# A change to a kernel

A Trainium2 kernel in raw Bass. Each change is traced through the code before it is run; then its result is given, and at the end why.

## The inputs

The reference program's inputs, by name, type and shape:

~~~text
x: float32 [3125, 256]
src: int32 [53125]
dst: int32 [53125]
edge_weight1: float32 [53125, 1]
node_vec1: float32 [3125, 1]
L0_gnn_att_w1: float32 [513, 256]
L0_gnn_att_b1: float32 [256]
L0_gnn_att_w2: float32 [256, 1]
L0_gnn_att_b2: float32 [1]
L0_gnn_mlp_w1: float32 [256, 256]
L0_gnn_mlp_b1: float32 [256]
L0_gnn_mlp_w2: float32 [256, 256]
L0_gnn_mlp_b2: float32 [256]
~~~

## The kernel

This version passes the check below. Parts that the changes do not touch are left out, as marked.

~~~python
import concourse.bass as bass
from concourse import mybir
from contextlib import ExitStack
def hyperbolic_gnn_layer(nc, x, src, dst, dist, att_w1, att_b1, att_w2, att_b2,
                         mlp_w1, mlp_b1, mlp_w2, mlp_b2, out):
    fp32 = mybir.dt.float32
    bf16 = mybir.dt.bfloat16
    i32 = mybir.dt.int32
    ALU = mybir.AluOpType
    ACT = mybir.ActivationFunctionType
    AX = mybir.AxisListType
    N, D = x.shape
    E = src.shape[0]
    P = 128
    NP = 125
    NB = N // NP
    EC = E // NP
    PAIR = 2 * P
    TG = 16
    PG = TG // 2
    LAG = 12
    NPAIR = (E + NB * (PAIR - 1)) // PAIR
    NG = -(-NPAIR // PG)
    assert NB * NP == N and EC * NP == E and NG % 2 == 1
    NPAIR = NG * PG
    J = 2 * NPAIR
    EPS = 1e-7
    SELF_MAX = -1.0000001
    MAGIC = 12582912.0
    NQ = -(-NB // 4)
    CHAIN = 11
    CHAIN_A = 6
    SC = 19
    MOVED = 160
    HOT = 4
    assert MOVED % HOT == 0
    SCATTERS = (EC - MOVED) // SC
    SC_LEFT = EC - MOVED - SCATTERS * SC
    LOW = 64
    WORD = 4096
    assert N < WORD
    ROOT50 = 50.0 ** 0.5
    sorted_dram = nc.dram_tensor("sorted_edges", (P * J, 2), fp32).ap()
    node_dram = nc.dram_tensor("node_rows", (N, 2 * D), fp32).ap()
    ctx = ExitStack()
    with ctx:
        def sb(name, shape, dt=fp32):
            return ctx.enter_context(nc.sbuf_tensor(name, shape, dt))
        def pb(name, shape, dt=fp32):
            return ctx.enter_context(nc.psum_tensor(name, shape, dt))
        def sem(name):
            return ctx.enter_context(nc.semaphore(name))
        parts = [sb(f"node_part{k}", [P, NB, 2 * D], bf16) for k in range(3)]
        sums = sb("sums", [P, NB, D])
        gathered = sb("gathered", [P, PG, 2, 2 * D])
        tangents = sb("tangents", [P, 2, TG, D])
        recs = sb("recs", [P, J + 6, 4])
        dist_parts = sb("dist_parts", [P, J + 6, 3], bf16)
        onehot = sb("onehot", [P, 2 * TG, P], bf16)
        onehot_t = sb("onehot_t", [P, 2, 2, P], bf16)
        weighted = sb("weighted", [P, 2, 2, P])
# ... lines 62 to 70 left out
        before = sb("before", [P, P])
# ... lines 72 to 78 left out
        neg0 = sb("neg0", [P, 2, 2])
        mink = sb("mink", [P, TG])
        xy = sb("xy", [P, 2, TG])
        uu = sb("uu", [P, 2, TG])
        logit = sb("logit", [P, 2, TG])
        wt = [sb(f"wt{k}", [P, TG]) for k in range(13)]
        weight = sb("weight", [P, 2, TG])
        small = sb("small", [P, 24, NB])
        counts = sb("counts", [P, NB])
# ... lines 88 to 91 left out
        def col(k):
            return sort[0:NP, k * EC:(k + 1) * EC]
# ... lines 94 to 111 left out
        tile_hot = flat_recs[:, J:J + HOT * J // 2].bitcast(bf16).rearrange("p (a j) -> p a j", a=HOT)
        slot_hot = onehot[:, 0:HOT, :]
        slot_val = onehot[:, HOT:7 * HOT, :].rearrange("p (a k) m -> p a k m", a=HOT)
        raw = sort[:, 0:2 * J].rearrange("p (j c) -> p j c", c=2)
        word = sort[:, 2 * J:3 * J]
# ... lines 117 to 123 left out
        hT = hidden[:, :, :, :].rearrange("p a i d -> p a (i d)")
        spare = onehot[:, :, :].rearrange("p t n -> p (t n)").bitcast(fp32)
        pf, rest = (spare[:, 2 * k * D:2 * (k + 1) * D].rearrange("p (a d) -> p a d", a=2) for k in range(2))
        w1c = spare[:, 4 * D:5 * D]
        b1row = spare[:, 5 * D:6 * D]
        w1c_parts = onehot[:, :, :].rearrange("p t n -> p (t n)")[:, 12 * D:15 * D].rearrange("p (k d) -> p k d", k=3)
        rest_d = hidden[:, :, :, :].rearrange("p a k d -> p (a k d)")[:, 0:J + 6]
        pair_iota = sb("pair_iota", [1, NPAIR])
        pair_acc = sb("pair_acc", [1, NPAIR])
        slot_idx = sb("slot_idx", [P, 2, SC], i32)
        slot_rec = sb("slot_rec", [P, 2, SC, 2])
        def quad_buffers(k):
            flat = parts[1][:, :, :].rearrange("p b d -> p (b d)").bitcast(fp32)
            return [flat[:, i * 1024:(i + 1) * 1024].rearrange("p (c n) -> p c n", c=2)
                    for i in range(2 * k, 2 * k + 2)]
        sumT, hidT = quad_buffers(0), quad_buffers(1)
        self_tangents = parts[0][0:NP, :, :].rearrange("p b d -> p (b d)").bitcast(fp32) \
            .rearrange("p (b d) -> p b d", d=D)
        mw1, mw2 = (parts[2][:, 4 * k:4 * k + 2, :].rearrange("p b d -> p (b d)").bitcast(fp32)
                    .rearrange("p (c d) -> p c d", c=2)[:, :, 0:D] for k in range(2))
        def quad(q):
            return range(4 * q, min(NB, 4 * q + 4))
        CHUNKS = (range(0, 10), range(10, 18), range(18, NB))
        def order(chunk):
            return [b for even in chunk[::2] for b in (even + 1, even) if b < chunk.stop]
        h_ps, z_ps, turn_ps, agg_ps = ([pb(f"{name}_ps{k}", [P, 2 * D]) for k in range(2)]
                                       for name in ("h", "z", "turn", "agg"))
        at_ps = [t[:, 0:P].bitcast(bf16) for t in turn_ps]
        def two(bank):
            return bank[:, :].rearrange("p (k d) -> p k d", k=2)
        s = {}
        for name in (
                "edges_in", "weights_in", "x_in", "mlp_in",
                "consts_ready", "pool_step", "pool_turn", "defaults", "w1_zeroed", "w1c_split", "table_zeros", "table_tails",
                "fill_out", "vec", "counted", "count_ps", "sort_done", "slot_filled",
                "scattered0", "scattered1", "recs_in", "tile_iota",
                "terms_ready", "hots_built", "hots_scaled", "hots_used", "recs_ready", "sort_over", "sums_zero", "base_done",
                "x_summed", "x_squared", "x_centred", "var_ready", "std_ready", "rstd_ready", "h_ready", "sq_setup", "theta_ready", "root_ready",
                "log_arg", "log_ready", "coef_ready", "ht_ps", "ht_sb", "pq_ps", "pf_ready",
                "part0", "rest_ready", "part1", "part2", "q_ready", "h_out", "q_out",
                "buckets_ready", "idx_ready", *(f"gath{j}" for j in range(PG)), "onehots", "at_ready",
                "at_copied", "expanded", "silu_done", "neg_done", "mink_done", "xy_done",
                "u_ready", "sq_done", "dot_done", "w_vec", "w_act", "weighted_ready",
                "agg_summed", "agg_added", "h_back", "x_back", "tail_agg", "self_u", "self_sq",
                "tail_ask", "tail_say", "t_ps", "t_sb", "m1_ps", "m1_sb", "m2_ps",
                "o_ready", "o_dot", "h_used", "o_sq", "y_begin", "y_scaled", "y_even", "y_ready", "y_sq", "out_ready", "out_done"):
            s[name] = sem(name)
        def wait(eng, name, value):
            if not (isinstance(value, int) and value <= 0):
                eng.wait_ge(s[name], value)
        block = ctx.enter_context(nc.Block())
        def groups(eng, body):
            for g in range(3):
                body((0, g))
            with eng.Fori(1, (NG - 1) // 2) as i:
                body((i, 1))
                body((i, 2))
        def at(g, per, plus):
            i, o = g
            return per * o + plus if isinstance(i, int) else i * (2 * per) + (per * o + plus)
        def pair(g, j, n):
            return (g[0], g[1] + (j + n) // PG), (j + n) % PG
        def there(g):
            return not (isinstance(g[0], int) and g[1] < 0)
        def pairs_left(per_pair, lag):
            for n in range(lag):
                per_pair(*pair((0, NG - 1), PG - lag, n))
        @block.sync
        def _(sp):
            for a, d in ((src, src_i), (dst, dst_i), (dist, dist_in)):
                sp.dma_start(d, a.rearrange("(p t) -> p t", p=NP)).then_inc(s["edges_in"], 16)
            sp.dma_start(xin, x.rearrange("(b l) d -> l b d", l=NP)).then_inc(s["x_in"], 16)
            for half in range(2):
                sp.dma_start(w1[:, :, half * D:(half + 1) * D],
                             att_w1[half * D:(half + 1) * D, :].rearrange("(c p) d -> p c d", p=P)) \
                    .then_inc(s["weights_in"], 16)
            for a, d in ((att_w1[2 * D:2 * D + 1, :], w1c), (att_b1[None, :], b1row),
                         (att_w2.rearrange("d o -> o d"), w2row), (mlp_b2[None, :], mb2row)):
                sp.dma_start(d[:, :], a.broadcast_to((P, D))).then_inc(s["weights_in"], 16)
            for c in range(2):
                sp.dma_start(mb1col[:, c:c + 1], mlp_b1[c * P:(c + 1) * P][:, None]).then_inc(s["weights_in"], 16)
            sp.dma_start(b2col[:, :], att_b2[None, :].broadcast_to((P, 1))).then_inc(s["weights_in"], 16)
            sp.wait_ge(s["defaults"], 1)
            sp.dma_start(sorted_dram.rearrange("(p j) c -> p (j c)", p=P),
                         flat_recs[:, 0:2 * J]).then_inc(s["fill_out"], 16)
            for k in range(3):
                sp.dma_start(parts[k][NP:P, :, 0:D],
                             flat_recs[NP:P, None, J * 3:J * 3 + D // 2].bitcast(bf16).broadcast_to((P - NP, NB, D))) \
                    .then_inc(s["table_zeros"], 16)
            sp.wait_ge(s["w1c_split"], 1)
            for k in range(3):
                sp.dma_start(parts[k][NP:P, :, D:2 * D],
                             w1c_parts[NP:P, k, None, :].broadcast_to((P - NP, NB, D))).then_inc(s["table_tails"], 16)
            rows = node_dram.rearrange("(b l) d -> l b d", l=NP)
            sp.wait_ge(s["h_ready"], NB)
            sp.dma_start(rows[:, :, 0:D], h).then_inc(s["h_out"], 16)
            sp.wait_ge(s["q_ready"], NB)
            sp.dma_start(rows[:, :, D:2 * D], xin).then_inc(s["q_out"], 16)
            for slot in range(2):
                sp.wait_ge(s[f"scattered{slot}"],
                           16 * (SC * ((SCATTERS + 1 - slot) // 2) + (SC_LEFT if SCATTERS % 2 == slot else 0)))
            sp.wait_ge(s["hots_built"], 4 * MOVED)
            sp.wait_ge(s["hots_scaled"], 4 * MOVED)
            sp.dma_start(raw.rearrange("p j c -> p (j c)"),
                         sorted_dram.rearrange("(p j) c -> p (j c)", p=P)).then_inc(s["recs_in"], 16)
            sp.wait_ge(s["expanded"], NPAIR)
            sp.wait_ge(s["u_ready"], J)
            sp.dma_start(h, rows[:, :, 0:D]).then_inc(s["h_back"], 16)
            for a, d in ((mlp_w1, mw1), (mlp_w2, mw2)):
                sp.dma_start(d, a.rearrange("(c p) d -> p c d", p=P)).then_inc(s["mlp_in"], 16)
            sp.wait_ge(s["agg_summed"], NPAIR)
            sp.wait_ge(s["sq_done"], J)
            sp.dma_start(xin, x.rearrange("(b l) d -> l b d", l=NP)).then_inc(s["x_back"], 16)
            for n, chunk in enumerate(CHUNKS):
                sp.wait_ge(s["out_ready"], n + 1)
                sp.dma_start(out[chunk.start * NP:chunk.stop * NP, :].rearrange("(b l) d -> l b d", l=NP),
                             xin[:, chunk.start:chunk.stop, :]).then_inc(s["out_done"], 16)
            sp.wait_ge(s["out_done"], 16 * len(CHUNKS))
        @block.gpsimd
        def _(pool):
            n = [0]
            def step(ins):
                n[0] += 1
                ins.then_inc(s["pool_step"], 1)
                pool.wait_ge(s["pool_step"], n[0])
            g = nc.gpsimd
            step(g.memset(recs[:, :, :], 0.0))
            pool.nop().then_inc(s["defaults"], 1)
            step(g.memset(ones[:, :], 1.0))
            step(g.affine_select(out=ident[:, :], in_=ones[:, :], compare_op=ALU.is_equal, fill=0.0, base=0,
# ... lines 254 to 260 left out
                        allow_small_or_imprecise_dtypes=True))
            step(g.tensor_copy(iota_b[:, :], iota_f[:, :]))
            pool.nop().then_inc(s["consts_ready"], 1)
            pool.wait_ge(s["weights_in"], 16 * 9)
            g.memset(w1[0:1, 0, :], 0.0).then_inc(s["w1_zeroed"], 1)
            pool.wait_ge(s["sort_done"], 1)
            pool.wait_ge(s["fill_out"], 16)
            pool.wait_ge(s["table_zeros"], 48)
            g.iota(tile_iota, pattern=[[1, J]], base=0, channel_multiplier=0,
                   allow_small_or_imprecise_dtypes=True).then_inc(s["tile_iota"], 1)
            def scatter(i, slot, first_use, count, cols=SC):
                base = i * (2 * SC) + slot * SC
                if not first_use:
                    pool.wait_ge(s[f"scattered{slot}"], count * (16 * SC))
                g.tensor_copy(slot_idx[0:NP, slot, 0:cols], row_i[:, bass.ds(base, cols)]).then_inc(s["slot_filled"], 1)
                g.tensor_copy(slot_rec[0:NP, slot, 0:cols, :], rec_src[:, bass.ds(base, cols), :]).then_inc(s["slot_filled"], 1)
                pool.wait_ge(s["slot_filled"], i * 4 + 2 * slot + 2)
                pool.nop().then_inc(s["pool_turn"], 1)
                for c in range(cols):
                    g.indirect_dma_start(sorted_dram,
                                         bass.IndirectOffsetOnAxis(ap=slot_idx[0:NP, slot, c:c + 1], axis=0),
                                         slot_rec[0:NP, slot, c, :], None).then_inc(s[f"scattered{slot}"], 16)
            steps = SCATTERS
            scatter(0, 0, True, 0)
            scatter(0, 1, True, 0)
            with pool.Fori(1, steps // 2) as i:
                scatter(i, 0, False, i)
                scatter(i, 1, False, i)
            if steps % 2:
                scatter(steps // 2, 0, False, steps // 2)
            if SC_LEFT:
                scatter(steps // 2, steps % 2, False, steps // 2, SC_LEFT)
            pool.wait_ge(s["recs_ready"], 1)
            pool.wait_ge(s["h_out"], 16)
            pool.wait_ge(s["q_out"], 16)
            pool.wait_ge(s["part2"], NB)
            pool.wait_ge(s["sq_setup"], NB)
            pool.wait_ge(s["h_used"], 1)
            dst_of = recs[:, :, 1].bitcast(i32)
            def gather(gr):
                for j in range(PG):
                    wait(pool, "expanded", at(gr, PG, j + 1 - PG))
                    wait(pool, "u_ready", at(gr, TG, 2 * j + 2 - TG))
                    g.tensor_copy(idx_now[:, j, :], dst_of[:, bass.ds(at(gr, TG, 2 * j), 2)]) \
                        .then_inc(s["idx_ready"], 1)
                    pool.wait_ge(s["idx_ready"], at(gr, PG, j + 1))
                    pool.nop().then_inc(s["pool_turn"], 1)
                    for k in range(2):
                        g.indirect_dma_start(gathered[:, j, k, :], None, node_dram,
                                             bass.IndirectOffsetOnAxis(ap=idx_now[:, j, k:k + 1], axis=0)) \
                            .then_inc(s[f"gath{j}"], 16)
            groups(pool, gather)
        @block.tensor
        def _(pe):
            t = nc.tensor
            pe.wait_ge(s["consts_ready"], 1)
            pe.wait_ge(s["counted"], 1)
            t.matmul(agg_ps[0][0:NP, 0:NB], before[0:NP, 0:NP], counts[0:NP, :], start=True, stop=True)
            t.matmul(agg_ps[1][:, 0:NB], ones[0:NP, :], counts[0:NP, :], start=True, stop=True).then_inc(s["count_ps"], 1)
            pe.wait_ge(s["weights_in"], 16 * 9)
            pe.wait_ge(s["h_ready"], NB)
            pe.wait_ge(s["w1_zeroed"], 1)
            def turn(b):
                wait(pe, "ht_sb", b - 1)
                for c in range(2):
                    last = t.transpose(turn_ps[b % 2][:, c * NP:(c + 1) * NP], h[:, b, c * P:(c + 1) * P],
                                       ident[0:NP, 0:NP])
                last.then_inc(s["ht_ps"], 1)
            def move_column(c, slot, first=False, last=False):
                pe.wait_ge(s["hots_built"], c * 4 + 4)
                pe.wait_ge(s["hots_scaled"], c * 4 + 4)
                for k in range(6):
                    ins = t.matmul(agg_ps[k // 3][:, 0:J], slot_val[0:NP, slot, k, :], tile_hot[0:NP, slot, :],
                                   start=(first and k % 3 == 0), stop=(last and k % 3 == 2))
                ins.then_inc(s["hots_used"], 1)
            turn(0)
            for b in range(NB):
                if b + 1 < NB:
                    turn(b + 1)
                pe.wait_ge(s["ht_sb"], b + 1)
                wait(pe, "pf_ready", b - 1)
                wait(pe, "q_ready", b - 1)
                for bank, half in ((z_ps, 0), (h_ps, 1)):
                    for c in range(2):
                        last = t.matmul(bank[b % 2][0:NP, 0:D], hT[:, b % 2, c * NP:(c + 1) * NP],
                                        w1[:, c, half * D:(half + 1) * D], start=(c == 0), stop=(c == 1))
                last.then_inc(s["pq_ps"], 1)
            for slot in range(HOT):
                move_column(slot, slot, first=(slot == 0))
            with pe.Fori(1, MOVED // HOT - 1) as i:
                for slot in range(HOT):
                    move_column(i * HOT + slot, slot)
            for slot in range(HOT):
                move_column(MOVED - HOT + slot, slot, last=(slot == HOT - 1))
            bucket = [t.alloc_register(f"pe_bucket{j}") for j in range(2)]
            pe.wait_ge(s["buckets_ready"], 1)
            pe.wait_ge(s["part2"], NB)
            pe.wait_ge(s["table_zeros"], 48)
            pe.wait_ge(s["table_tails"], 48)
            pe.wait_ge(s["sq_setup"], NB)
            def turn_onehots(gr, j):
                slot, ring = j % 2, (gr[1] % 2) * TG + 2 * j
                wait(pe, "onehots", at(gr, 3 * PG, 3 * j + 3))
                wait(pe, "at_copied", at(gr, PG, j - 1))
                for k in range(2):
                    last = t.transpose(at_ps[slot][:, k * P:(k + 1) * P], onehot[:, ring + k, :], ident_b[:, :])
                last.then_inc(s["at_ready"], 1)
            def load_bucket(gr, j):
                t.reg_load(bucket[j % 2], bucket_of[0:1, bass.ds(at(gr, PG, j), 1)])
            def expand(gr, j):
                slot = j % 2
                b = t.snap(bucket[slot])
                wait(pe, "at_copied", at(gr, PG, j + 1))
                wait(pe, f"gath{j}", at(gr, 32, 32))
                wait(pe, "u_ready", at(gr, TG, 2 * j - 2))
                wait(pe, "silu_done", at(gr, PG, j - 1))
                for k in range(2):
                    h_out, z_out = (bank[slot][:, k * D:(k + 1) * D] for bank in (h_ps, z_ps))
                    for part in range(3):
                        for o, half in ((h_out, 0), (z_out, 1)):
                            t.matmul(o, onehot_t[:, slot, k, :],
                                     parts[part][:, bass.ds(b, 1), half * D:(half + 1) * D],
                                     start=(part == 0), stop=(part == 2 and half == 0))
                    last = t.matmul(z_out, ident[:, :], gathered[:, j, k, D:2 * D], start=False, stop=True)
                last.then_inc(s["expanded"], 1)
            def add_up(gr, j):
                if not there(gr):
                    return
                slot, par = j % 2, gr[1] % 2
                wait(pe, "weighted_ready", at(gr, TG, 2 * j + 2))
                wait(pe, "agg_added", at(gr, PG, j + 1))
                for k in range(2):
                    last = t.matmul(agg_ps[slot][0:NP, 0:D], weighted[:, slot, k, 0:NP],
                                    tangents[:, par, 2 * j + k, :], start=(k == 0), stop=(k == 1))
                last.then_inc(s["agg_summed"], 1)
            def pe_group(gr):
                for j in range(PG):
                    expand(gr, j)
                    turn_onehots(*pair(gr, j, 2))
                    load_bucket(*pair(gr, j, 1))
                    add_up(*pair(gr, j, -LAG - 1))
            turn_onehots((0, 0), 0)
            turn_onehots((0, 0), 1)
# ... lines 404 to 407 left out
            def turn_sums(q):
                pe.wait_ge(s["tail_agg"], q + 1)
                wait(pe, "t_sb", 2 * q)
                for c in range(2):
                    for n, b in enumerate(quad(q)):
                        last = t.transpose(turn_ps[c][:, n * NP:(n + 1) * NP], sums[0:NP, b, c * P:(c + 1) * P],
                                           ident[0:NP, 0:NP])
                last.then_inc(s["t_ps"], 1)
# ... lines 416 to 435 left out
        def _(act):
# ... lines 437 to 452 left out
            for b in range(NB):
                wait(act, "x_squared", NB if b == 0 else 0)
                a.activation(xin[:, b, :], xin[:, b, :], ACT.Identity, bias=small[0:NP, 14, b:b + 1]) \
                    .then_inc(s["x_centred"], 1)
# ... lines 457 to 474 left out
            def scale_column(c, slot, first_use=False):
                if not first_use:
                    act.wait_ge(s["hots_used"], c + (1 - HOT))
                act.wait_ge(s["hots_built"], c * 4 + 1)
                for k in range(2, 6):
                    part = (*word_parts, *dist_terms)[k]
                    a.activation(slot_val[0:NP, slot, k, :], slot_hot[0:NP, slot, :], ACT.Copy,
                                 scale=part[:, bass.ds(c + (EC - MOVED), 1)]).then_inc(s["hots_scaled"], 1)
            def copy_turn(b):
                act.wait_ge(s["ht_ps"], b + 1)
                wait(act, "pq_ps", b - 1)
                a.activation(hT[:, b % 2, 0:2 * NP], turn_ps[b % 2][:, 0:2 * NP], ACT.Copy).then_inc(s["ht_sb"], 1)
            def second_part(b):
                act.wait_ge(s["rest_ready"], 2 * b + 2)
                a.activation(parts[1][0:NP, b, :].rearrange("p (a d) -> p a d", a=2), rest[0:NP, :, :], ACT.Copy) \
                    .then_inc(s["part1"], 1)
            def self_square(b):
                act.wait_ge(s["self_u"], b + 1)
                wait(act, "self_sq", b - 1)
                a.activation(square_out[0:NP, b % 2, 0:D - 1], self_u[:, b % 2, 1:D], ACT.Square,
                             accum_out=small[0:NP, 17, b:b + 1]).then_inc(s["self_sq"], 1)
# ... lines 496 to 519 left out
            def say(o, i, f, scale=1.0, cols=range(NB)):
                n_said[0] += 1
                act.wait_ge(s["tail_ask"], n_said[0])
                a.activation(small[0:NP, o, cols.start:cols.stop], small[0:NP, i, cols.start:cols.stop], f,
                             scale=scale).then_inc(s["tail_say"], 1)
# ... lines 525 to 527 left out
            def copy_turned(gr, j):
                slot = j % 2
                wait(act, "at_ready", at(gr, PG, j + 1))
                wait(act, "expanded", at(gr, PG, j - 1))
                a.activation(onehot_t[:, slot, :, :].rearrange("p k e -> p (k e)"), at_ps[slot], ACT.Copy) \
                    .then_inc(s["at_copied"], 1)
            def hidden_layer(gr, j):
                slot = j % 2
                wait(act, "expanded", at(gr, PG, j + 1))
                wait(act, "dot_done", at(gr, TG, 2 * j - 2))
                a.activation(hidden[:, slot, :, :], two(z_ps[slot]), ACT.Silu) \
                    .then_inc(s["silu_done"], 1)
            def square_tangents(gr, j):
                if not there(gr):
                    return
                par = gr[1] % 2
                for k in range(2):
                    wait(act, "u_ready", at(gr, TG, 2 * j + k + 1))
                    wait(act, "sq_done", at(gr, TG, 2 * j + k - 1))
                    a.activation(square_out[:, k, 0:D - 1], tangents[:, par, 2 * j + k, 1:D], ACT.Square,
                                 accum_out=uu[:, par, 2 * j + k:2 * j + k + 1]).then_inc(s["sq_done"], 1)
            def roots(gr):
# ... lines 550 to 558 left out
                a.preload_act_table_set("natural_log_exp_and_others")
                wait(act, "dot_done", at(gr, TG, TG))
                for n, (after, o, i, f, scale, bias) in enumerate(asks):
                    wait(act, "w_vec", at(gr, CHAIN, after))
                    if n in (1, 3):
                        wait(act, "w_act", at(gr, CHAIN_A, n))
                    a.activation(o[:, :], i if n == 4 else i[:, :], f, scale=scale, bias=bias).then_inc(s["w_act"], 1)
            def weigh_onehots(gr, j):
                if not there(gr):
                    return
                slot, par = j % 2, gr[1] % 2
                wait(act, "w_vec", at(gr, CHAIN, CHAIN))
                wait(act, "agg_summed", at(gr, PG, j - 1))
                for k in range(2):
                    a.activation(weighted[:, slot, k, 0:NP], onehot[:, par * TG + 2 * j + k, 0:NP], ACT.Copy,
                                 scale=weight[:, par, 2 * j + k:2 * j + k + 1]).then_inc(s["weighted_ready"], 1)
            def act_group(gr):
                for j in range(PG):
                    weigh_onehots(*pair(gr, j, -LAG))
                    hidden_layer(gr, j)
                    copy_turned(*pair(gr, j, 2))
                    square_tangents(*pair(gr, j, -1))
                    if j == 1:
                        roots((gr[0], gr[1] - 1))
# ... lines 583 to 587 left out
            groups(act, act_group)
            square_tangents((0, NG - 1), PG - 1)
            roots((0, NG - 1))
            pairs_left(weigh_onehots, LAG)
            def square_outs(q):
                for b in quad(q):
                    act.wait_ge(s["o_ready"], b + 1)
                    wait(act, "o_sq", b - 1)
                    a.activation(square_out[0:NP, b % 2, 0:D - 1], sums[0:NP, b, 1:D], ACT.Square,
                                 accum_out=small[0:NP, 18, b:b + 1]).then_inc(s["o_sq"], 1)
# ... lines 598 to 617 left out
            def square_ys(chunk):
                for b in order(chunk):
                    if b % 2:
                        a.activation(sums[0:NP, b, :], sums[0:NP, b, :], ACT.Copy, scale=small[0:NP, 8, b:b + 1]) \
                            .then_inc(s["y_scaled"], 1)
                for b in order(chunk):
                    n_y[0] += 1
                    act.wait_ge(s["y_ready"], n_y[0])
                    wait(act, "y_sq", n_y[0] - 2)
                    a.activation(square_out[0:NP, n_y[0] % 2, 0:D - 1], sums[0:NP, b, 1:D], ACT.Square,
                                 accum_out=small[0:NP, 13, b:b + 1]).then_inc(s["y_sq"], 1)
# ... lines 629 to 636 left out
        def _(dve):
            v = nc.vector
            n = [0]
            def step(ins):
                n[0] += 1
                ins.then_inc(s["vec"], 1)
                dve.wait_ge(s["vec"], n[0])
            def mark(ins):
                n[0] += 1
                ins.then_inc(s["vec"], 1)
                return n[0]
            def sm(k, rows=NP):
                return small[0:rows, k, :]
# ... lines 650 to 658 left out
            dve.wait_ge(s["vec"], n[0])
            dve.nop().then_inc(s["counted"], 1)
            step(v.memset(ones_row, 1.0))
            step(v.tensor_copy(dst_f, dst_i))
# ... lines 663 to 675 left out
            step(v.tensor_scalar(off[0:NP, 4, :], off[0:NP, 3, :], -1.0, None, ALU.add))
            dve.nop().then_inc(s["base_done"], 1)
            def rank(b):
                return mark(v.tensor_tensor_scan(scans[b % 3], ones_row, inds[b], off[0:NP, 4, b:b + 1],
                                                 ALU.mult, ALU.add))
            ranked, picked = rank(0), 0
            for b in range(NB + 1):
                ranks, ranked = ranked, rank(b + 1) if b + 1 < NB else 0
                if b:
                    dve.wait_ge(s["vec"], picked)
                if b > 1:
                    mark(v.tensor_tensor(pos, pos, picks[(b - 1) % 2], ALU.add))
                if b < NB:
                    dve.wait_ge(s["vec"], ranks)
                    picked = mark(v.tensor_tensor(pos if b == 0 else picks[b % 2], inds[b], scans[b % 3], ALU.mult))
                if b == NB - 8:
                    dve.wait_ge(s["x_squared"], NB)
# ... lines 693 to 703 left out
            step(v.tensor_copy(row_i, pos))
            dve.nop().then_inc(s["sort_done"], 1)
            dve.wait_ge(s["weights_in"], 16 * 9)
            step(v.tensor_scalar(nb2col[:, :], b2col[:, :], -1.0, None, ALU.mult))
# ... lines 708 to 710 left out
            step(v.tensor_tensor(w1c_parts[:, 2, :], w1c[:, :], w1c_parts[:, 1, :], ALU.subtract))
            dve.nop().then_inc(s["w1c_split"], 1)
            dve.wait_ge(s["h_ready"], NB)
            step(v.tensor_scalar(sm(3), h[:, :, 0], 1.0 + EPS, None, ALU.max))
            step(v.tensor_scalar(sm(4), sm(3), -1.0, None, ALU.add))
            step(v.scalar_tensor_tensor(sm(5), sm(3), 1.0, sm(4), ALU.add, ALU.mult))
            dve.nop().then_inc(s["theta_ready"], 1)
            dve.wait_ge(s["root_ready"], 2)
            step(v.tensor_tensor(sm(8), sm(6), sm(3), ALU.add))
            dve.nop().then_inc(s["log_arg"], 1)
            step(v.tensor_scalar(sm(7), sm(7), 1e-15, None, ALU.max))
            step(v.reciprocal(sm(10), sm(7)))
            dve.wait_ge(s["log_ready"], 1)
            step(v.tensor_tensor(sm(11), sm(9), sm(10), ALU.mult))
            dve.nop().then_inc(s["coef_ready"], 1)
            step(v.tensor_tensor(sm(12), h[:, :, 0], h[:, :, 0], ALU.mult))
            step(v.tensor_tensor(sm(12), sm(2), sm(12), ALU.subtract))
# ... lines 728 to 740 left out
            def build_column(c, slot, first_use=False):
                here = bass.ds(c + (EC - MOVED), 1)
                if not first_use:
                    dve.wait_ge(s["hots_used"], c + (1 - HOT))
                v.tensor_scalar(slot_hot[0:NP, slot, :], iota_b[0:NP, :], slot_f[:, here], None,
                                ALU.is_equal).then_inc(s["hots_built"], 1)
                v.tensor_scalar(tile_hot[0:NP, slot, :], tile_iota[0:NP, :], tile_f[:, here], None,
                                ALU.is_equal).then_inc(s["hots_built"], 1)
                for k in range(2):
                    v.tensor_scalar(slot_val[0:NP, slot, k, :], iota_b[0:NP, :], slot_f[:, here],
                                    word_parts[k][:, here], ALU.is_equal, ALU.mult).then_inc(s["hots_built"], 1)
            def third_part(b):
                dve.wait_ge(s["part1"], b + 1)
                v.tensor_tensor(parts[2][0:NP, b, :].rearrange("p (a d) -> p a d", a=2), rest[0:NP, :, :],
                                parts[1][0:NP, b, :].rearrange("p (a d) -> p a d", a=2),
                                ALU.subtract).then_inc(s["part2"], 1)
# ... lines 757 to 787 left out
            step(v.memset(bucket_of[:, NPAIR:NPAIR + 1], 0))
            dve.nop().then_inc(s["buckets_ready"], 1)
            asked = [0]
            def ask():
                asked[0] += 1
                dve.nop().then_inc(s["tail_ask"], 1)
                dve.wait_ge(s["tail_say"], asked[0])
            step(v.tensor_scalar(sm(14), h[:, :, 0], EPS, None, ALU.max))
            step(v.reciprocal(sm(0), sm(14)))
            dve.wait_ge(s["self_sq"], NB)
            step(v.tensor_tensor(sm(1), h[:, :, 0], sm(12), ALU.mult))
            step(v.tensor_tensor(sm(1), sm(1), h[:, :, 0], ALU.add))
            step(v.tensor_tensor(sm(1), sm(1), sm(1), ALU.mult))
            step(v.tensor_tensor(sm(2), sm(17), sm(1), ALU.subtract))
            step(v.tensor_scalar(sm(2), sm(2), EPS, None, ALU.max))
            step(v.reciprocal(sm(3), sm(2)))
            step(v.tensor_scalar(sm(4), sm(12), -1.0, -1.0, ALU.mult, ALU.add))
            step(v.scalar_tensor_tensor(sm(19), sm(12), 1.0, sm(4), ALU.subtract, ALU.mult))
            ask()
            step(v.tensor_tensor(sm(21), sm(20), sm(12), ALU.subtract))
            ask()
            step(v.tensor_tensor(sm(5), sm(22), sm(22), ALU.mult))
            step(v.scalar_tensor_tensor(sm(19), sm(5), 50.0, sm(3), ALU.min, ALU.mult))
            ask()
            dve.nop().then_inc(s["h_used"], 1)
            dve.wait_ge(s["recs_in"], 16)
            dve.wait_ge(s["hots_used"], MOVED)
            step(v.tensor_tensor(word, raw[:, :, 0], agg_ps[0][:, 0:J], ALU.add))
            step(v.tensor_copy(word_i, word))
            step(v.tensor_scalar(recs[:, 0:J, 1].bitcast(i32), word_i, WORD - 1, None, ALU.bitwise_and))
            step(v.tensor_scalar(high_i, word_i, WORD.bit_length() - 1, None, ALU.logical_shift_right))
            step(v.tensor_copy(recs[:, 0:J, 0], high_i))
            step(v.memset(recs[:, J:, :], 0.0))
            dve.nop().then_inc(s["recs_ready"], 1)
            step(v.tensor_scalar(recs[:, :, 0], recs[:, :, 0], -1.0, None, ALU.add))
            step(v.tensor_tensor(recs[:, 0:J, 2], raw[:, :, 1], agg_ps[1][:, 0:J], ALU.add))
            dve.nop().then_inc(s["sort_over"], 1)
            step(v.tensor_copy(dist_parts[:, :, 0], recs[:, :, 2]))
            step(v.tensor_tensor(rest_d, recs[:, :, 2], dist_parts[:, :, 0], ALU.subtract))
            step(v.tensor_copy(dist_parts[:, :, 1], rest_d))
            step(v.tensor_tensor(dist_parts[:, :, 2], rest_d, dist_parts[:, :, 1], ALU.subtract))
            dve.nop().then_inc(s["agg_added"], 1)
            dve.nop().then_inc(s["agg_added"], 1)
            bucket = [v.alloc_register(f"dve_bucket{j}") for j in range(2)]
            def build_onehot(gr, j, k):
                ring = (gr[1] % 2) * TG + 2 * j
                wait(dve, "weighted_ready", at(gr, TG, 2 * j + 2 - 2 * TG))
                v.tensor_scalar(onehot[:, ring + k, 0:NP], iota_b[:, 0:NP],
                                recs[:, bass.ds(at(gr, TG, 2 * j + k), 1), 0], None,
                                ALU.is_equal).then_inc(s["onehots"], 1)
            def build_distance(gr, j):
                ring = (gr[1] % 2) * TG + 2 * j
                v.tensor_copy(onehot[:, ring:ring + 2, NP:P], dist_parts[:, bass.ds(at(gr, TG, 2 * j), 2), :]) \
                    .then_inc(s["onehots"], 1)
            def attention_dot(gr, j, k):
                if not there(gr):
                    return
                slot, par = j % 2, gr[1] % 2
                wait(dve, "silu_done", at(gr, PG, j + 1))
                wait(dve, "dot_done", at(gr, TG, 2 * j + k - 1))
                v.tensor_tensor_reduce(out=dot_out[:, k, :], in0=hidden[:, slot, k, :], in1=w2row[:, :],
                                       scale=1.0, scalar=0.0, op0=ALU.mult, op1=ALU.add,
                                       accum_out=logit[:, par, 2 * j + k:2 * j + k + 1]) \
                    .then_inc(s["dot_done"], 1)
            def load_bucket(gr, j):
                if there(gr):
                    v.reg_load(bucket[j % 2], bucket_of[0:1, bass.ds(at(gr, PG, j), 1)])
            def add_sums(gr, j):
                if not there(gr):
                    return
                b = v.snap(bucket[j % 2])
                wait(dve, "agg_summed", at(gr, PG, j + 1))
                wait(dve, "agg_added", at(gr, PG, j + 2))
                v.tensor_tensor(sums[0:NP, bass.ds(b, 1), :], agg_ps[j % 2][0:NP, None, 0:D],
                                sums[0:NP, bass.ds(b, 1), :], ALU.add).then_inc(s["agg_added"], 1)
            def vec_pair(gr, j, between):
                slot, par = j % 2, gr[1] % 2
                new, old = pair(gr, j, 3), pair(gr, j, -1)
                build_onehot(*new, 0)
                wait(dve, "expanded", at(gr, PG, j + 1))
                v.scalar_tensor_tensor(neg0[:, slot, :], two(h_ps[slot])[:, :, 0], -1.0,
                                       gathered[:, j, :, 0], ALU.mult, ALU.mult).then_inc(s["neg_done"], 1)
                build_onehot(*new, 1)
                build_distance(*new)
                between(0)
                wait(dve, "neg_done", at(gr, PG, j + 1))
                for k in range(2):
                    wait(dve, "mink_done", at(gr, TG, 2 * j + k - 1))
                    v.tensor_tensor_reduce(out=mink_out[:, k, 0:D - 1], in0=h_ps[slot][:, k * D + 1:(k + 1) * D],
                                           in1=gathered[:, j, k, 1:D], scale=1.0,
                                           scalar=neg0[:, slot, k:k + 1], op0=ALU.mult, op1=ALU.add,
                                           accum_out=mink[:, 2 * j + k:2 * j + k + 1]).then_inc(s["mink_done"], 1)
                between(1)
                add_sums(*pair(gr, j, -LAG - 2))
                attention_dot(*old, 0)
                wait(dve, "mink_done", at(gr, TG, 2 * j + 2))
                v.tensor_scalar(xy[:, par, 2 * j:2 * j + 2], mink[:, 2 * j:2 * j + 2], SELF_MAX, None,
                                ALU.min).then_inc(s["xy_done"], 1)
                between(2)
                attention_dot(*old, 1)
                wait(dve, "xy_done", at(gr, PG, j + 1))
                for k in range(2):
                    v.scalar_tensor_tensor(tangents[:, par, 2 * j + k, :], h_ps[slot][:, k * D:(k + 1) * D],
                                           xy[:, par, 2 * j + k:2 * j + k + 1], gathered[:, j, k, 0:D],
                                           ALU.mult, ALU.add).then_inc(s["u_ready"], 1)
                between(3)
            PLACES = ((0, 0), (0, 1), (0, 2), (1, 0), (1, 1), (2, 0), (2, 1), (2, 2), (2, 3), (3, 0), (3, 1))
            assert len(PLACES) == CHAIN
            def to_weight(gr, step_no):
                if not there(gr):
                    return
                par = gr[1] % 2
                xys = xy[:, par, :]
                wait(dve, "w_vec", at(gr, CHAIN, step_no - 1))
                if step_no == 1:
                    ins = v.tensor_scalar(wt[0][:, :], xys, -1.0, -1.0, ALU.mult, ALU.add)
                elif step_no == 2:
                    ins = v.tensor_tensor(wt[7][:, :], tangents[:, par, :, 0], tangents[:, par, :, 0], ALU.mult)
                elif step_no == 3:
                    ins = v.scalar_tensor_tensor(wt[1][:, :], xys, 1.0, wt[0][:, :], ALU.subtract, ALU.mult)
                elif step_no == 4:
                    wait(dve, "sq_done", at(gr, TG, TG))
                    ins = v.tensor_tensor(wt[8][:, :], uu[:, par, :], wt[7][:, :], ALU.subtract)
                elif step_no == 5:
                    ins = v.tensor_scalar(wt[8][:, :], wt[8][:, :], EPS, None, ALU.max)
                elif step_no == 6:
                    wait(dve, "w_act", at(gr, CHAIN_A, 2))
                    ins = v.tensor_tensor(wt[5][:, :], wt[3][:, :], xys, ALU.subtract)
                elif step_no == 7:
                    wait(dve, "w_act", at(gr, CHAIN_A, 5))
                    ins = v.tensor_scalar(wt[11][:, :], wt[9][:, :], 1.0, None, ALU.add)
                elif step_no == 8:
                    ins = v.reciprocal(wt[12][:, :], wt[11][:, :])
                elif step_no == 9:
                    ins = v.tensor_tensor(wt[0][:, :], wt[12][:, :], recs[:, bass.ds(at(gr, TG, 0), TG), 2],
                                          ALU.mult)
                elif step_no == 10:
                    wait(dve, "w_act", at(gr, CHAIN_A, 6))
                    ins = v.scalar_tensor_tensor(wt[1][:, :], wt[10][:, :], ROOT50, wt[6][:, :],
                                                 ALU.min, ALU.mult)
                else:
                    ins = v.tensor_tensor(weight[:, par, :], wt[0][:, :], wt[1][:, :], ALU.mult)
                ins.then_inc(s["w_vec"], 1)
            def vec_group(gr):
                for j in range(PG):
                    def between(place):
                        if (j, place) in PLACES:
                            to_weight((gr[0], gr[1] - 1), PLACES.index((j, place)) + 1)
                    vec_pair(gr, j, between)
                    load_bucket(*pair(gr, j, -LAG - 1))
            for j in range(3):
                for k in range(2):
                    build_onehot((0, 0), j, k)
                build_distance((0, 0), j)
            dve.wait_ge(s["sums_zero"], 1)
            groups(dve, vec_group)
            add_sums(*pair((0, NG - 1), PG - 1, -LAG - 1))
            for k in range(2):
                attention_dot((0, NG - 1), PG - 1, k)
            for step_no in range(1, CHAIN + 1):
                to_weight((0, NG - 1), step_no)
            def last_sums(gr, j):
                load_bucket(gr, j)
                add_sums(gr, j)
            pairs_left(last_sums, LAG + 1)
            dve.wait_ge(s["h_back"], 16)
            dve.wait_ge(s["agg_added"], NPAIR + 2)
            def trail(ins):
                mark(ins)
                dve.wait_ge(s["vec"], n[0] - 1)
            def fix_component_0(q):
                b0, b1 = quad(q).start, quad(q).stop
                for b in quad(q):
                    trail(v.tensor_tensor_reduce(out=mink_out[0:NP, b % 2, 0:D - 1], in0=h[:, b, 1:D],
                                                 in1=sums[0:NP, b, 1:D], scale=1.0, scalar=0.0, op0=ALU.mult,
                                                 op1=ALU.add, accum_out=small[0:NP, 23, b:b + 1]))
                dve.wait_ge(s["vec"], n[0])
                step(v.tensor_tensor(sums[0:NP, b0:b1, 0], small[0:NP, 23, b0:b1], small[0:NP, 0, b0:b1], ALU.mult))
                dve.nop().then_inc(s["tail_agg"], 1)
            def self_logmap(q):
                for b in quad(q):
                    mark(v.scalar_tensor_tensor(self_tangents[:, b, :], h[:, b, :], small[0:NP, 12, b:b + 1],
                                                h[:, b, :], ALU.mult, ALU.add))
                dve.wait_ge(s["vec"], n[0])
                for b in quad(q):
                    mark(v.scalar_tensor_tensor(self_tangents[:, b, :], self_tangents[:, b, :],
                                                small[0:NP, 20, b:b + 1], mb2row[0:NP, :], ALU.mult, ALU.add))
                dve.wait_ge(s["vec"], n[0])
            def out_dot(b):
                dve.wait_ge(s["o_ready"], b + 1)
                wait(dve, "o_dot", b - 1)
                v.tensor_tensor_reduce(out=dot_out[0:NP, b % 2, 0:D - 1], in0=h[:, b, 1:D], in1=sums[0:NP, b, 1:D],
                                       scale=1.0, scalar=0.0, op0=ALU.mult, op1=ALU.add,
                                       accum_out=small[0:NP, 16, b:b + 1]).then_inc(s["o_dot"], 1)
# ... lines 982 to 1018 left out
            for e, o in ((7, 21), (8, 22)):
                step(v.tensor_tensor(sm(e), sm(e), sm(11), ALU.mult))
                step(v.tensor_tensor(sm(o), sm(o), sm(10), ALU.mult))
                step(v.tensor_tensor(sm(e), sm(e), sm(o), ALU.add))
            dve.nop().then_inc(s["y_begin"], 1)
            dve.wait_ge(s["x_back"], 16)
            odd = [0]
            def make_ys(chunk):
                for b in order(chunk):
                    if b % 2:
# ... lines 1029 to 1031 left out
                        dve.wait_ge(s["y_scaled"], odd[0])
                    else:
                        if b + 1 == chunk.stop:
                            v.tensor_scalar(sums[0:NP, b, :], sums[0:NP, b, :], small[0:NP, 8, b:b + 1], None,
# ... lines 1036 to 1039 left out
            def finish(chunk):
                b0, b1 = chunk.start, chunk.stop
                dve.wait_ge(s["y_sq"], b1)
                step(v.tensor_scalar(small[0:NP, 14, b0:b1], small[0:NP, 13, b0:b1], 1.0, None, ALU.add))
                ask()
                step(v.tensor_copy(sums[0:NP, b0:b1, 0], small[0:NP, 15, b0:b1]))
                step(v.tensor_tensor(xin[:, b0:b1, :], xin[:, b0:b1, :], sums[0:NP, b0:b1, :], ALU.add))
                dve.nop().then_inc(s["out_ready"], 1)
            for n_chunk, chunk in enumerate(CHUNKS):
                make_ys(chunk)
# ... lines 1050 to 1052 left out
_INS = ["x", "src", "dst", "edge_weight1", "L0_gnn_att_w1", "L0_gnn_att_b1", "L0_gnn_att_w2", "L0_gnn_att_b2",
        "L0_gnn_mlp_w1", "L0_gnn_mlp_b1", "L0_gnn_mlp_w2", "L0_gnn_mlp_b2"]
def kernel(**inputs):
# ... lines 1056 to 1061 left out
    for name in _INS:
# ... lines 1063 to 1066 left out
        args.append(nc.dram_tensor(f"in_{name}_dram", a.shape, _mybir.dt.from_np(a.dtype), kind="ExternalInput").ap())
    shape = inputs["x"].shape
    args.append(nc.dram_tensor("out_0_dram", shape, _mybir.dt.from_np(_np.dtype("float32")),
# ... lines 1070 to 1074 left out
~~~

## The check

Each version is built for the chip and then run in the instruction-level simulator with its race detector on. The run must end, and the outputs must be finite and agree with the reference within bounds. A version can fail by a data race, a semaphore race, a deadlock, NaN or inf, wrong values, a read of memory that it has not written, or a refusal by the build. The simulator fills memory that was never written with NaN and refuses most reads of bytes that still belong to an earlier tile.

## Change 1, to the kernel above

~~~diff
--- before.py
+++ after.py
@@ -161,7 +161,7 @@
                 "x_summed", "x_squared", "x_centred", "var_ready", "std_ready", "rstd_ready", "h_ready", "sq_setup", "theta_ready", "root_ready",
                 "log_arg", "log_ready", "coef_ready", "ht_ps", "ht_sb", "pq_ps", "pf_ready",
                 "part0", "rest_ready", "part1", "part2", "q_ready", "h_out", "q_out",
-                "buckets_ready", "idx_ready", *(f"gath{j}" for j in range(PG)), "onehots", "at_ready",
+                "buckets_ready", "idx_ready", *(f"gath{j}" for j in range(PG)), "onehots", "distances", "dist_split", "at_ready",
                 "at_copied", "expanded", "silu_done", "neg_done", "mink_done", "xy_done",
                 "u_ready", "sq_done", "dot_done", "w_vec", "w_act", "weighted_ready",
                 "agg_summed", "agg_added", "h_back", "x_back", "tail_agg", "self_u", "self_sq",
@@ -297,6 +297,12 @@
             pool.wait_ge(s["sq_setup"], NB)
             pool.wait_ge(s["h_used"], 1)
             dst_of = recs[:, :, 1].bitcast(i32)
+            FIRST = 4
+            def place_distance(gr, j):
+                ring = (gr[1] % 2) * TG + 2 * j
+                wait(pool, "weighted_ready", at(gr, TG, 2 * j + 2 - 2 * TG))
+                g.tensor_copy(onehot[:, ring:ring + 2, NP:P], dist_parts[:, bass.ds(at(gr, TG, 2 * j), 2), :]) \
+                    .then_inc(s["distances"], 1)
             def gather(gr):
                 for j in range(PG):
                     wait(pool, "expanded", at(gr, PG, j + 1 - PG))
@@ -309,7 +315,16 @@
                         g.indirect_dma_start(gathered[:, j, k, :], None, node_dram,
                                              bass.IndirectOffsetOnAxis(ap=idx_now[:, j, k:k + 1], axis=0)) \
                             .then_inc(s[f"gath{j}"], 16)
+                    if isinstance(gr[0], int) and gr[1] == 0:
+                        if j == 1:
+                            pool.wait_ge(s["dist_split"], 1)
+                            for first in range(FIRST):
+                                place_distance(gr, first)
+                    else:
+                        place_distance(*pair(gr, j, -FIRST))
             groups(pool, gather)
+            for n_left in range(FIRST + 2):
+                place_distance(*pair((0, NG - 1), PG - FIRST, n_left))
         @block.tensor
         def _(pe):
             t = nc.tensor
@@ -360,7 +375,8 @@
             pe.wait_ge(s["sq_setup"], NB)
             def turn_onehots(gr, j):
                 slot, ring = j % 2, (gr[1] % 2) * TG + 2 * j
-                wait(pe, "onehots", at(gr, 3 * PG, 3 * j + 3))
+                wait(pe, "onehots", at(gr, TG, 2 * j + 2))
+                wait(pe, "distances", at(gr, PG, j + 1))
                 wait(pe, "at_copied", at(gr, PG, j - 1))
                 for k in range(2):
                     last = t.transpose(at_ps[slot][:, k * P:(k + 1) * P], onehot[:, ring + k, :], ident_b[:, :])
@@ -826,6 +842,7 @@
             step(v.tensor_tensor(rest_d, recs[:, :, 2], dist_parts[:, :, 0], ALU.subtract))
             step(v.tensor_copy(dist_parts[:, :, 1], rest_d))
             step(v.tensor_tensor(dist_parts[:, :, 2], rest_d, dist_parts[:, :, 1], ALU.subtract))
+            dve.nop().then_inc(s["dist_split"], 1)
             dve.nop().then_inc(s["agg_added"], 1)
             dve.nop().then_inc(s["agg_added"], 1)
             bucket = [v.alloc_register(f"dve_bucket{j}") for j in range(2)]
@@ -835,10 +852,6 @@
                 v.tensor_scalar(onehot[:, ring + k, 0:NP], iota_b[:, 0:NP],
                                 recs[:, bass.ds(at(gr, TG, 2 * j + k), 1), 0], None,
                                 ALU.is_equal).then_inc(s["onehots"], 1)
-            def build_distance(gr, j):
-                ring = (gr[1] % 2) * TG + 2 * j
-                v.tensor_copy(onehot[:, ring:ring + 2, NP:P], dist_parts[:, bass.ds(at(gr, TG, 2 * j), 2), :]) \
-                    .then_inc(s["onehots"], 1)
             def attention_dot(gr, j, k):
                 if not there(gr):
                     return
@@ -868,7 +881,6 @@
                 v.scalar_tensor_tensor(neg0[:, slot, :], two(h_ps[slot])[:, :, 0], -1.0,
                                        gathered[:, j, :, 0], ALU.mult, ALU.mult).then_inc(s["neg_done"], 1)
                 build_onehot(*new, 1)
-                build_distance(*new)
                 between(0)
                 wait(dve, "neg_done", at(gr, PG, j + 1))
                 for k in range(2):
@@ -938,7 +950,6 @@
             for j in range(3):
                 for k in range(2):
                     build_onehot((0, 0), j, k)
-                build_distance((0, 0), j)
             dve.wait_ge(s["sums_zero"], 1)
             groups(dve, vec_group)
             add_sums(*pair((0, NG - 1), PG - 1, -LAG - 1))
~~~

### Trace

1. Hunks in order.
- Semaphore list: adds `distances` and `dist_split`.
- Pool: defines `FIRST = 4` and `place_distance`, which copies `dist_parts` into columns NP:P of two `onehot` tiles, waits `weighted_ready` and increments `distances`.
- Pool `gather`: in group 0 at j = 1 it waits `dist_split` and places pairs 0..3; in later groups it places `pair(gr, j, -FIRST)`. After the groups come six further places.
- PE `turn_onehots`: the `onehots` target goes from 3 per pair to 2, and a `distances` wait is added.
- DVE: a nop increments `dist_split` after the last `dist_parts` step.
- DVE: `build_distance` is deleted, with its call in `vec_pair` and its call in the prologue.

2. Counting `onehots`. After the change only `build_onehot` increments it, with k = 0 and 1, so pair p leaves it at 2p+2. The wait is `at(gr, TG, 2 * j + 2)`: pair 0 gives 2, pair 8 (group 1, j = 0) gives 16+2 = 18, and pair 24 (i = 1, o = 1) gives 32+16+2 = 50 = 2·24+2. No other printed wait names `onehots`.

3. Counting `distances`. Group 0 places pairs 0, 1, 2, 3. Group 1 j = 0 calls `pair((0,1), 0, -4)`: (0-4)//8 = -1 and (0-4)%8 = 4, so pair 4 of group 0. At j = 4 it is (0,1), 0, so pair 8. In the Fori, i = 1, o = 1, j = 0 gives ((1,0), 4), that is 16+4 = pair 20; group 2 ended at j = 7 with pair 19. The order is unbroken. The last group ends at NPAIR-5. The tail runs `pair((0, NG - 1), 4, n)` for n = 0..5: NPAIR-4 through NPAIR+1. Total NPAIR+2. PE's last turn is `pair(gr, 7, 2)` in group NG-1, pair NPAIR+1, wanting NPAIR+2. The counts agree exactly.

4. Does the group-0 test misfire in the Fori? There `gr[0]` is not an int, so the else branch runs. Among the three unrolled groups only g = 0 has `gr[1] == 0`.

5. Ring parity. Pool and PE both use `(gr[1] % 2) * TG + 2 * j`. (1,0) is group 2, even; `i * (2 * per)` keeps parity. In the tail, NG-1 is even because the kernel asserts `NG % 2 == 1`, and group NG takes ring half 1. DVE's `build_onehot` uses the same expression, so all three meet in the same tile.

6. Read range. The largest pair, NPAIR+1, reads `dist_parts` columns J+2 and J+3; the buffer has J+6. Columns J and up were zeroed in `recs` and copied by `dist_parts[:, :, 0]` and its successors over every column. No unwritten bytes are read.

7. Is `dist_parts` complete when Pool reads it? Each writer is in `step`, which ends with `dve.wait_ge(s["vec"], n[0])`, and the nop follows. The PSUM page of the Trainium skill warns that an increment on a trailing nop does not signal completion of earlier engine work; here DVE has already waited for the completing increment before the nop, so that warning does not bite. Pool waits `dist_split` once before its first place, and later places follow in program order.

8. What lay in `onehot` before? With D = 256, `slot_hot` is tiles 0..3, `slot_val` tiles 4..27, `w1c_parts` tiles 24..29, and `pf`, `rest`, `w1c`, `b1row` tiles 0..23. Pairs 0..3 write tiles 0..7, and now pair 3 is placed without any `expanded` wait. PE reads of `slot_val` end with `hots_used`, on which DVE waits MOVED before the steps leading to `dist_split`; the DVE writes and the ACT reads and writes of `slot_hot`/`slot_val` precede those reads through `hots_built` and `hots_scaled`. `pf` and `rest` uses end with `part2`, for which Pool waits NB. The DMA out of `w1c_parts`, partitions NP:P, touches tiles 24..29, pairs 12..14; Pool places pair 12 after gathering pair 16, which wants `expanded` 9, and PE passed `table_tails` 48 before its first expand. Ordered.

9. Reuse of a ring slot. Pair p overwrites the tile pair p-16 used. The only reader of columns NP:P is the PE transpose of p-16, since `weigh_onehots` reads `0:NP`. Pair 16 waits `weighted_ready` 32+2-32 = 2. More directly, gathering pair 20 waited `expanded` 20-7 = 13, incremented by PE after turn 0; the skill's TensorE page says matmuls complete in program order. In the tail, pair NPAIR+1 follows gather NPAIR-1, which waited `expanded` NPAIR-8, past turn NPAIR-15. The write-after-read closes.

10. Does Pool overlap DVE on one tile? DVE writes `0:NP`, bytes 0..249; Pool writes bytes 250..255. The ranges are disjoint. The transpose reads both, behind separate semaphores.

11. Start-up deadlock? DVE reaches `dist_split` after `recs_in`, `hots_used` and `tail_say`, none of which needs a gather; Pool has already incremented everything for the sort. PE turn 0 wants `distances` 1, supplied after gather 1. Turn 4 comes after expand 2 and needs `distances` 5, placed after gather 8. Gather 8 wants `expanded` 1 and `u_ready` 2, both from pair 0, which need nothing of turn 4. Gathers 2..7 have waits at or below zero, skipped.

12. Steady state. Place p follows gather p+4, which needs `expanded` and `u_ready` of pair p-4. Turn p stands after expand p-2, so there are two pairs of slack. Place p also needs ACT to weigh p-16, at ACT iteration p-4. That requires `copy_turned(p-3)`, hence place p-3, earlier; `agg_summed` through p-18, done at PE iteration p-5; and `w_vec` CHAIN. For p-16 at position 0 of its group, step 11 falls at DVE place (3, 1) of the next group, iteration p-5, needing expand p-5 and, through `w_act`, the `roots` of that group. Part of `roots` is left out, but its waits are not altered. Every dependency points to a smaller pair index.

13. Does a stalled place starve a gather? While place p waits, gathers through p+4 are issued, and the blockers lie at iterations p-4 and below. PE needs gather p-2 at most before turn p. No cycle. In the tail no gathers remain, and the `weighted_ready` target for NPAIR+1 is pair NPAIR-15, weighed at ACT iteration NPAIR-3, inside the loop.

14. Neighbours and legality. The Pool copy is bf16 to bf16, both in SBUF, all 128 partitions, shape [P, 2, 3]; a 2-byte operand may start at byte 250. GpSimd's lack of PSUM access is untouched. The skill's GPSIMD page warns that Pool cores are not synchronised between instructions: the preceding `idx_now` copy has its own `idx_ready` wait and shares no bytes with the new one. Only Pool increments `distances`, and only DVE `dist_split`. On DVE the deleted copy's neighbours retain `neg_done` and `mink_done`; nothing waited for the copy except PE.

15. Weighing. No fault was found in counts, parity, aliasing or dependency cycles. The riskiest new access is Pool's write of columns NP:P on reuse of the ring, closed by `wait(pool, "expanded", at(gr, PG, j + 1 - PG))` and the `weighted_ready` wait. The forecast is that the version passes; what doubt is left concerns the omitted lines.

Verdict before the run: it passes the check (chance of passing: 90 in 100).

### Result

The version passed the check.

## Why change 1 passed

A near version deadlocked:

~~~text
DeadlockException: Deadlock detected!
simulate(): machine quiescent with 6 timeline(s) still parked — deadlock:
  The program has branches, so an instruction said to be still to come may never run.
  Core 0: PE is stuck at I-4549 (EventSemaphore, just before kernel.py:382): distances (Sem165) is 232 and must be >= 233. Everything found on this core that adds to it has run; PL I-1379 (TensorCopy, kernel.py:304) is the last in program order.
[cut]
~~~

From that version to this one:

~~~diff
--- before.py
+++ after.py
@@ -324,6 +324,6 @@
                         place_distance(*pair(gr, j, -FIRST))
             groups(pool, gather)
-            for j in range(PG - FIRST, PG):
-                place_distance((0, NG - 1), j)
+            for n_left in range(FIRST + 2):
+                place_distance(*pair((0, NG - 1), PG - FIRST, n_left))
         @block.tensor
         def _(pe):
~~~

The place most easily broken is the end of the `distances` stream. Pool places four pairs behind its gathers, while PE turns one-hots two pairs ahead: `turn_onehots(*pair(gr, j, 2))` in the last group at j = 7 asks for pair NPAIR+1, and the wait is `wait(pe, "distances", at(gr, PG, j + 1))`, so the target is NPAIR+2. Group 0 places four pairs and each later group eight, which leaves `groups(pool, gather)` at NPAIR-4. The tail `for n_left in range(FIRST + 2)` adds six and reaches NPAIR+2, with `place_distance(*pair((0, NG - 1), PG - FIRST, n_left))` carrying the last two into group NG.

The near version's tail, `for j in range(PG - FIRST, PG)`, adds only four and ends at NPAIR. Its message says `distances` "is 232 and must be >= 233" and that everything found that adds to it has run. With NPAIR = 232 (29 groups of 8, an odd count as the assert demands), 233 is the target for pair NPAIR, the first turn past the real pairs. The rule comes from the code: the sum of increments must reach the largest wait, lookahead included.

On a chip. No chip run of this version is shown, and a pass in the simulator leaves that open.

The trace in hindsight. The forecast was right. Step 3 decided it: it counted NPAIR-4 after the groups, six more in the tail, and PE's last demand of NPAIR+2; the message's 232 and 233 fit that count with NPAIR = 232. Steps 5 and 6 cover the two extra pairs' ring half and their zeroed columns. Steps 8 and 12 rest partly on left-out lines (the writers of `w1c_parts`, part of `roots`). The passing run with the race detector settles, for the simulator, the aliasing doubt of step 8, the slot reuse of step 9 and the cycle question of steps 11 to 13.

To carry over. When a producer that runs behind is moved to another engine and its consumer looks ahead past the last item, add up prologue, loop and tail increments and compare the total with the consumer's largest wait, lookahead items included.
